# Tile orders of segments 0 and 3, the schedule around routing and scan, uneven shares of scan states per tile, and the last layer-norm statistic moved into the norm step

A Trainium2 kernel in raw Bass, reviewed for correctness before it was run.

## The reference

~~~python
import numpy as np
import jax
import jax.numpy as jnp
def _softmax(x, axis=-1):
    return jax.nn.softmax(x, axis=axis)
def _gelu(x):
    return jax.nn.gelu(x, approximate=True)
def _silu(x):
    return jax.nn.silu(x)
def _sigmoid(x):
    return jax.nn.sigmoid(x)
def _layernorm(x, axis=-1, eps=1e-05):
    m = jnp.mean(x, axis=axis, keepdims=True)
    v = jnp.var(x, axis=axis, keepdims=True)
    return (x - m) / jnp.sqrt(v + eps)
def _scatter_add(tgt, idx, src, axis=0):
    return tgt.at[idx].add(src)
def _segment_sum(src, seg, n):
    return jax.ops.segment_sum(src, seg, n)
kernel_name = 'mk_macaron_d1_jaxref_r8_2f255a'
def setup_inputs(seed: int=0):
    np.random.seed(seed)
    _w = jnp.asarray
    def _L0_attn_setup():
        import jax, jax.numpy as jnp
        import numpy as np
        D_INNER = 256
        D_STATE = 16
        key = jax.random.key(seed)
        k1, k2 = jax.random.split(key)
        B, L = (4, 256)
        x = jax.random.normal(k1, (B, L, D_INNER), dtype=jnp.float32)
        A_init = jnp.arange(1, D_STATE + 1, dtype=jnp.float32)
        A_log = jnp.log(jnp.broadcast_to(A_init[None, :], (D_INNER, D_STATE)))
        D = jnp.ones((D_INNER,), dtype=jnp.float32)
        fan_in = D_INNER
        bound = 1.0 / np.sqrt(fan_in)
        W_xproj = jax.random.uniform(k2, (D_INNER + 2 * D_STATE, D_INNER), minval=-bound, maxval=bound, dtype=jnp.float32)
        return {'x': x, 'A_log': A_log, 'D': D, 'W_xproj': W_xproj}
    _L0_attn_in = _L0_attn_setup()
    def _L0_ffn_setup():
        import jax, jax.numpy as jnp
        import numpy as np
        E, TOPK, H, I, NSH = (8, 2, 256, 640, 2)
        B, S = (2, 128)
        key = jax.random.key(seed)
        ks = jax.random.split(key, 8)
        sc = 0.02
        return {'x': jax.random.normal(ks[0], (B, S, H), dtype=jnp.float32), 'w_router': jax.random.normal(ks[1], (E, H), dtype=jnp.float32), 'wg': jax.random.normal(ks[2], (E, I, H), dtype=jnp.float32) * sc, 'wu': jax.random.normal(ks[3], (E, I, H), dtype=jnp.float32) * sc, 'wd': jax.random.normal(ks[4], (E, H, I), dtype=jnp.float32) * sc, 'sg': jax.random.normal(ks[5], (NSH, I, H), dtype=jnp.float32) * sc, 'su': jax.random.normal(ks[6], (NSH, I, H), dtype=jnp.float32) * sc, 'sd': jax.random.normal(ks[7], (NSH, H, I), dtype=jnp.float32) * sc}
    _L0_ffn_in = _L0_ffn_setup()
    _d = {'L0_attn_x': _L0_attn_in['x'], 'L0_attn_A_log': _L0_attn_in['A_log'], 'L0_attn_D': _L0_attn_in['D'], 'L0_attn_W_xproj': _L0_attn_in['W_xproj'], 'L0_ffn_w_router': _L0_ffn_in['w_router'], 'L0_ffn_wg': _L0_ffn_in['wg'], 'L0_ffn_wu': _L0_ffn_in['wu'], 'L0_ffn_wd': _L0_ffn_in['wd'], 'L0_ffn_sg': _L0_ffn_in['sg'], 'L0_ffn_su': _L0_ffn_in['su'], 'L0_ffn_sd': _L0_ffn_in['sd']}
    _x0 = _d['L0_attn_x']
    _d['L0_attn_x'] = jax.random.normal(jax.random.fold_in(jax.random.key(seed), 1), (4, 256, 256), dtype=_x0.dtype)
    del _x0
    return _d
def reference(L0_attn_x, L0_attn_A_log, L0_attn_D, L0_attn_W_xproj, L0_ffn_w_router, L0_ffn_wg, L0_ffn_wu, L0_ffn_wd, L0_ffn_sg, L0_ffn_su, L0_ffn_sd):
    def _L0_attn_ref(x, A_log, D, W_xproj):
        import jax, jax.numpy as jnp
        import numpy as np
        D_INNER = 256
        D_STATE = 16
        Bsz, L, Dm = x.shape
        N = A_log.shape[1]
        x_proj = jnp.einsum('bld,ed->ble', x, W_xproj)
        dt = jax.nn.softplus(x_proj[..., :Dm])
        B_ssm = x_proj[..., Dm:Dm + N]
        C_ssm = x_proj[..., Dm + N:]
        A = -jnp.exp(A_log)
        def step(h, inp):
            x_t, dt_t, B_t, C_t = inp
            A_bar = jnp.exp(dt_t[..., None] * A)
            B_bar = dt_t[..., None] * B_t[:, None, :]
            h = A_bar * h + B_bar * x_t[..., None]
            y_t = jnp.einsum('bdn,bn->bd', h, C_t) + D * x_t
            return (h, y_t)
        xs = (jnp.swapaxes(x, 0, 1), jnp.swapaxes(dt, 0, 1), jnp.swapaxes(B_ssm, 0, 1), jnp.swapaxes(C_ssm, 0, 1))
        h0 = jnp.zeros((Bsz, Dm, N), dtype=x.dtype)
        _, ys = jax.lax.scan(step, h0, xs)
        return jnp.swapaxes(ys, 0, 1)
    def _L0_ffn_ref(x, w_router, wg, wu, wd, sg, su, sd):
        import jax, jax.numpy as jnp
        import numpy as np
        E, TOPK, H, I, NSH = (8, 2, 256, 640, 2)
        B, S = (2, 128)
        b, s, h = x.shape
        xt = x.reshape(-1, h)
        T = xt.shape[0]
        logits = jnp.einsum('th,eh->te', xt.astype(jnp.float32), w_router.astype(jnp.float32))
        scores = jax.nn.sigmoid(logits)
        topk_w, topk_i = jax.lax.top_k(scores, TOPK)
        topk_w = topk_w / jnp.sum(topk_w, axis=-1, keepdims=True)
        comb = jnp.zeros((T, E), dtype=xt.dtype)
        comb = comb.at[jnp.arange(T)[:, None], topk_i].add(topk_w.astype(xt.dtype))
        gate = jax.nn.silu(jnp.einsum('th,eih->tei', xt, wg))
        up = jnp.einsum('th,eih->tei', xt, wu)
        expert_out = jnp.einsum('tei,ehi->teh', gate * up, wd)
        out = jnp.einsum('te,teh->th', comb, expert_out)
        sgate = jax.nn.silu(jnp.einsum('th,jih->tji', xt, sg))
        sup = jnp.einsum('th,jih->tji', xt, su)
        out = out + jnp.einsum('tji,jhi->th', sgate * sup, sd)
        return out.reshape(b, s, h)
    x = L0_attn_x
    x = x + 0.5 * _L0_ffn_ref(_layernorm(x, axis=-1), L0_ffn_w_router, L0_ffn_wg, L0_ffn_wu, L0_ffn_wd, L0_ffn_sg, L0_ffn_su, L0_ffn_sd)
    x = x + _L0_attn_ref(_layernorm(x, axis=-1), L0_attn_A_log, L0_attn_D, L0_attn_W_xproj)
    x = x + 0.5 * _L0_ffn_ref(_layernorm(x, axis=-1), L0_ffn_w_router, L0_ffn_wg, L0_ffn_wu, L0_ffn_wd, L0_ffn_sg, L0_ffn_su, L0_ffn_sd)
    return x
_drawn_inputs = setup_inputs
def setup_inputs(seed=0):
    import zlib
    import numpy as np
    out = dict(_drawn_inputs(seed))
    spreads = {'L0_attn_D': (1.0, 0.2)}
    factors = {'L0_ffn_w_router': 4.585, 'L0_ffn_wg': 3.966, 'L0_ffn_wu': 3.882, 'L0_ffn_wd': 3.939}
    for name, (base, spread) in spreads.items():
        noise = np.random.default_rng([zlib.crc32(name.encode()), seed]).standard_normal(out[name].shape)
        drawn = base * np.exp(spread * noise) if base else spread * noise
        out[name] = jnp.asarray(drawn.astype(out[name].dtype))
    for name, factor in factors.items():
        out[name] = (out[name] * factor).astype(out[name].dtype)
    return out
~~~

## The kernel before

This version passed the check below.

Parts that the change does not touch are left out, as marked.

~~~python
import concourse.bass as bass
from concourse import mybir
from contextlib import ExitStack
P = 128
B, L, H = 4, 256, 256
N = 16
E, I, NSH = 8, 640, 2
HALF = 512
TT = HALF // P
KC = H // P
IC = I // P
GU = 2 * I
NE = E + NSH
XE = H + 2 * N
WHOLE = 5
GROUP = 32
MIXED = [(5, 5, 5), (0, 0, 2), (1, 1, 3), (6, 6, 7)]
MT = len(MIXED)
STATIC0 = WHOLE * P
FREE0 = STATIC0 + MT * 3 * GROUP
OWN = [g for tile in MIXED for g in tile]
ROOM = [(P if e < WHOLE else 0) + GROUP * OWN.count(e) for e in range(E)]
GROUPS_MAX = 30
OVER_MAX = GROUPS_MAX - MT
ROWS = -(-(FREE0 + GROUPS_MAX * GROUP + P - GROUP) // P) * P
CLEARED = ROWS // P
OVER_ROW = FREE0 + MT * GROUP
OVER_CLEARED = (ROWS - OVER_ROW) // P
STEPS = 16
FILL = 12
BASE = [P * e if e < WHOLE else STATIC0 + GROUP * OWN.index(e) for e in range(E)]
STEP = [STATIC0 + GROUP * OWN.index(e) - P - P * e if e < WHOLE and e in OWN else 0 for e in range(E)]
OVER = [FREE0 - ROOM[e] - BASE[e] - STEP[e] for e in range(E)]
SHARED = [[("shared", E + k, t) for t in range(TT)] for k in range(NSH)]
ROUTED = [("whole", e, e) for e in range(WHOLE)] + [("mixed", None, m) for m in range(MT)]
ORDERS = [SHARED[0] + SHARED[1][:2] + ROUTED + SHARED[1][2:],
          SHARED[0] + SHARED[1][:1] + ROUTED + SHARED[1][1:],
          SHARED[0] + SHARED[1][:2] + ROUTED + SHARED[1][2:],
          SHARED[0] + ROUTED + SHARED[1]]
SEGS = len(ORDERS)
SEG_TILES = len(ORDERS[0])
TILES = SEGS * SEG_TILES
LIST = [tile for order in ORDERS for tile in order]
DIRECT = [set(range(TT + 2)), {0, 1}, {0, 1}, {j for j in range(SEG_TILES) if ORDERS[3][j][0] == "shared"}]
def kind_of(n):
    return LIST[n][0]
def expert_of(n):
    return LIST[n][1]
def index_of(n):
    return LIST[n][2]
def routed(n):
    return kind_of(n) != "shared"
def segment(n):
    return n // SEG_TILES
def first_routed(s):
# ... lines 56 to 61 left out
    return sum(1 for m in range(n + 1) if loaded(m))
def first_shared_load(s):
    some = [n for n in range(s * SEG_TILES, (s + 1) * SEG_TILES) if loaded(n) and not routed(n)]
    return some[0] if some else None
def mixed_upto(n):
    return sum(1 for m in range(n + 1) if kind_of(m) == "mixed")
def moves(n, q, which):
    return sum(2 if kind_of(m) == "mixed" else 1 for m in range(n + 1) if m % 2 == q and which(m))
def half_states(first, n, part):
    a = PER_TILE * (n - first) - 1
    a, b = (a, a + 2) if part == 0 else (a + 2, a + PER_TILE)
    if n == first:
        a, b = (0, 0) if part == 0 else (0, 2)
    return range(a, b)
def slot_loads(h, m):
    return h * len(range(m % SLOTS, N, SLOTS)) + m // SLOTS + 1
HALVES = KC * N
PER_TILE = 3
SLOTS = 3
S1, S2, S3 = SEG_TILES, 2 * SEG_TILES, 3 * SEG_TILES
SCHEDULE = [
    ("N1", "P", 0), ("N2", "P", 0), ("T", "P", 0), ("R1", 0), ("start",), ("R2", 0), ("S", 0, 0), ("S", 0, 1),
    ("tiles", 0, 6), ("N1", "P", 1), ("N2", "P", 1), ("tiles", 6, 8), ("T", "P", 1), ("tiles", 8, 9), ("R1", 1),
    ("scored", 9, 1), ("second", 9), ("R2", 1), ("S", 1, 0), ("S", 1, 1), ("tiles", 10, S1 - 2), ("O", 0), ("G", 0),
    ("tiles", S1 - 2, S1 - 1), ("C", 0, 0, 2), ("tiles", S1 - 1, S1), ("C", 0, 2, 3), ("first", S1), ("C", 0, 3, TT),
    ("N1", "A", 0), ("second", S1), ("N2", "A", 0), ("first", S1 + 1), ("T", "A", 0), ("second", S1 + 1), ("X1", 0),
    ("scan", S1 + 2, S1 + 13, 0), ("first", S1 + 13), ("Y", 0), ("N1", "P", 2), ("N2", "P", 2), ("second", S1 + 13),
    ("O", 1), ("G", 1), ("first", S1 + 14), ("T", "P", 2), ("second", S1 + 14), ("R1", 2),
    ("scored", S1 + 15, 2), ("second", S1 + 15), ("R2", 2), ("S", 2, 0), ("tiles", S2 - 1, S2), ("C", 1, 0, TT), ("N1", "A", 1),
    ("S", 2, 1), ("tiles", S2, S2 + 1), ("N2", "A", 1), ("first", S2 + 1), ("T", "A", 1), ("second", S2 + 1), ("X1", 1),
    ("scan", S2 + 2, S2 + 13, 1), ("first", S2 + 13), ("Y", 1), ("N1", "P", 3), ("N2", "P", 3), ("second", S2 + 13),
    ("first", S2 + 14), ("T", "P", 3), ("second", S2 + 14), ("O", 2), ("R1", 3),
    ("scored", S2 + 15, 3), ("second", S2 + 15), ("R2", 3), ("S", 3, 0), ("S", 3, 1), ("G", 2),
    ("tiles", S2 + 16, S3 + 6), ("C", 2, 0, TT), ("tiles", S3 + 6, S3 + 13), ("O", 3), ("G", 3),
    ("tiles", S3 + 13, TILES - 2), ("C", 3, 0, 2), ("first", TILES - 2), ("C", 3, 2, TT), ("second", TILES - 2),
    ("tiles", TILES - 1, TILES),
]
def last_ahead_of_overflow(s):
    last = None
    for step in SCHEDULE:
        if step[0] in ("tiles", "scan"):
            last = step[2] - 1
        elif step[0] == "second":
            last = step[1]
        elif step == ("O", s):
            return last
NORM = {key: k for k, key in enumerate(x[1:] for x in SCHEDULE if x[0] == "N1")}
def build(nc, x_in, alog_in, d_in, wx_in, wr_in, wg_in, wu_in, wd_in, sg_in, su_in, sd_in,
# ... lines 110 to 112 left out
    ALU = mybir.AluOpType
    ACT = mybir.ActivationFunctionType
    AX = mybir.AxisListType
    xg_dram = [nc.dram_tensor(f"xg_rows{s}", [TT * P + ROWS, H], fp32, kind="Internal").ap() for s in range(2)]
    yg_dram = [nc.dram_tensor(f"yg_rows{s}", [ROWS, H], fp32, kind="Internal").ap() for s in range(2)]
    bc_dram = nc.dram_tensor("bc_rows", [2, 2 * N, HALF], fp32, kind="Internal").ap()
    ctx = ExitStack()
    with ctx:
        def sb(name, shape, dt=fp32):
            return ctx.enter_context(nc.sbuf_tensor(name, shape, dt))
        def sem(name):
            return ctx.enter_context(nc.semaphore(name))
# ... lines 125 to 189 left out
        ps = ctx.enter_context(nc.psum_tensor("ps", [P, 8 * 512], fp32))
# ... lines 191 to 261 left out
        s_y = [sem(f"s_y{k}") for k in range(2)]
        s_fin = sem("s_fin")
        s_none = sem("s_none")
        s_odone = sem("s_odone")
        over_sems = ("oxg", "otr", "oxt", "ogu", "otanh", "oa", "oh", "ohp", "oht", "odn", "oev", "oy")
        s_o = [{name: sem(f"s_{name}{s}") for name in over_sems} for s in range(SEGS)]
        N_CST = 6
        N_SC = 2 * TT * 16
        EARLY = (E + 1, 0)
        LATE = {3: (1, 2), 4: (3, 4), 5: (5,), 6: (6,), 7: (7,)}
        def weights_of(e):
            g, u, d, k = (wg_in, wu_in, wd_in, e) if e < E else (sg_in, su_in, sd_in, e - E)
            return ((w_gu4[:, e, :, 0:I], g[k]), (w_gu4[:, e, :, I:GU], u[k]), (w_dn4[:, e, :, :], d[k]))
        block = ctx.enter_context(nc.Block())
        @block.sync
        def _(sp):
            sp.dma_start(xres[:, 0:TT, :], x_in[0:HALF, :].rearrange("(t p) h -> p t h", p=P)).then_inc(s_xin, 16)
            for dst, src in ((ident[:, :], ident_in), (wr[:, :, :], wr_in), (keys[:, :, :], keys_in),
                             (upper[:, :], upper_in), (slots[:, :], slots_in), (plan[:, :], plan_in)):
                sp.dma_start(dst, src).then_inc(s_cst, 16)
            for k, (dst, src) in enumerate(weights_of(E)):
                sp.dma_start(dst, src).then_inc(s_w[E][k], 16)
            sp.wait_ge(s_zero, 1)
            sp.dma_start(xg_dram[0][TT * P:TT * P + CLEARED * P, :].rearrange("(p a) h -> p a h", p=P),
                         zeros.rearrange("p (a h) -> p a h", a=1).to_broadcast([P, CLEARED, H])
                         ).then_inc(s_clr[0], 16)
            for dst, src in ((aneg[:, :], alog_in), (dpar[:, :], d_in), (wx[:, :, :], wx_in)):
                sp.dma_start(dst, src).then_inc(s_par, 16)
            sp.dma_start(xres[:, TT:, :], x_in[HALF:, :].rearrange("(t p) h -> p t h", p=P)).then_inc(s_xin2, 16)
            def load_weights(e):
                for k, (dst, src) in enumerate(weights_of(e)):
                    sp.dma_start(dst, src).then_inc(s_w[e][k], 16)
            def load_rows(n):
                q, m, rows = n % 2, index_of(n), xg_dram[segment(n) % 2]
                if kind_of(n) == "mixed":
                    a, b = TT * P + FREE0 + m * GROUP, TT * P + STATIC0 + m * 3 * GROUP
                    sp.dma_start(xg[0:GROUP, q, :], rows[a:a + GROUP, :]).then_inc(s_xg[q], 16)
                    sp.dma_start(xg[GROUP:P, q, :], rows[b:b + 3 * GROUP, :]).then_inc(s_xg[q], 16)
                else:
                    a = m * P if kind_of(n) == "shared" else (TT + m) * P
                    sp.dma_start(xg[:, q, :], rows[a:a + P, :]).then_inc(s_xg[q], 16)
            def store_rows(n):
                q, m, rows = n % 2, index_of(n), yg_dram[segment(n) % 2]
                if segment(n) >= 2 and n == first_routed(segment(n)):
                    sp.wait_ge(s_comb, TT * (segment(n) - 1))
                sp.wait_ge(s_ev, n + 1)
                if kind_of(n) == "mixed":
                    a, b = FREE0 + m * GROUP, STATIC0 + m * 3 * GROUP
                    sp.dma_start(rows[a:a + GROUP, :], ob[0:GROUP, q, :]).then_inc(s_y[q], 16)
                    sp.dma_start(rows[b:b + 3 * GROUP, :], ob[GROUP:P, q, :]).then_inc(s_y[q], 16)
                else:
                    sp.dma_start(rows[m * P:(m + 1) * P, :], ob[:, q, :]).then_inc(s_y[q], 16)
# ... lines 314 to 332 left out
            def load_bc(h, m):
                sp.dma_start(bcs[m % SLOTS], bc_dram[h].rearrange("(c m) t -> m c t", c=2)[m:m + 1]
                             .to_broadcast([P, 2, HALF])).then_inc(s_bcl[m % SLOTS], 16)
            def states(first, n, part, h):
                for g in half_states(first, n, part):
                    m = g // KC + SLOTS
# ... lines 339 to 399 left out
        def _(pe):
# ... lines 401 to 414 left out
            def gate_up_mixed(n, free, c0, c1):
# ... lines 416 to 427 left out
                return last
            def gate_up(n, free, c0, c1):
                return gate_up_mixed(n, free, c0 * P, c1 * P) if kind_of(n) == "mixed" else gate_up_fixed(n, c0, c1)
            def down_fixed(n):
# ... lines 432 to 468 left out
            def rows_of(n):
                if n + 2 < TILES and loaded(n + 2):
                    pe.wait_ge(s_xg[n % 2], 16 * moves(n + 2, n % 2, loaded))
                    turn_rows(xg[:, n % 2, :], rows_turned(n % 2)).then_inc(s_tr, 1)
            def rest_of_gate_up(n):
                if n < TILES:
                    if n > 1:
                        pe.wait_ge(s_ev, n - 1)
                    gate_up(n, free[n], 8, 2 * IC).then_inc(s_up, 1)
            def turn_logits(s):
                pe.wait_ge(s_lgc, s + 1)
                nc.tensor.transpose(bank6[:, P:2 * P], turned_logits, ident[:, :]).then_inc(s_lg, 1)
                held[:] = [(s_neg, s + 1)]
            def first(n, router=None):
                q = n % 2
                if n + 1 < TILES:
                    first_use(n + 1, 0)
                    first_use(n + 1, 1)
                    if loaded(n + 1):
                        pe.wait_ge(s_xtc, turned(n + 1))
                    free[n + 1] = free_expert(segment(n + 1), index_of(n + 1)) if kind_of(n + 1) == "mixed" else None
                    gate_up(n + 1, free[n + 1], 0, 4)
                if router is not None:
                    turn_logits(router)
                if kind_of(n) == "mixed":
                    pe.wait_ge(s_h, n + 1)
                    turn_hidden(hb[:, q, :], hidden_turned(q)).then_inc(s_tr6, 1)
                    rows_of(n)
                if n + 1 < TILES:
                    gate_up(n + 1, free[n + 1], 4, 8).then_inc(s_gate, 1)
                rest_of_gate_up(n + 1)
            def second(n):
                first_use(n, 2)
                if kind_of(n) == "mixed":
# ... lines 503 to 553 left out
            for step in SCHEDULE:
                kind = step[0]
                if kind == "T":
                    k = NORM[step[1:]]
                    banks_free()
                    for t in range(TT):
                        pe.wait_ge(s_xn, TT * k + t + 1)
                        for d in range(KC):
                            at = (t // 2 * 4 + d * 2 + t % 2) * P
                            last = nc.tensor.transpose(both_banks[:, at:at + P],
                                                       xn[step[1]][:, t, d * P:(d + 1) * P], ident[:, :])
                        if t % 2 == 1:
                            last.then_inc(s_xnp, 1)
                    held[:] = [(s_xnt, 2 * (k + 1))]
                elif kind == "R1":
                    s = step[1]
                    pe.wait_ge(s_xnt, 2 * (NORM["P", s] + 1))
                    for d in range(KC):
                        for t in range(TT):
                            last = nc.tensor.matmul(bank6[t * GROUP:(t + 1) * GROUP, 0:P], wr[:, d, :],
                                                    xnt[:, d, t * P:(t + 1) * P], start=(d == 0), stop=(d == KC - 1))
                    last.then_inc(s_lg, 1)
                    held[:] = []
                elif kind == "R2":
                    s = step[1]
                    pe.wait_ge(s_oh, s + 1)
                    banks_free()
                    flat = both[:, :, :].rearrange("p t e -> p (t e)")
                    nc.tensor.matmul(bank7[:, 0:TT * E], upper[:, :], flat, start=True, stop=True)
                    nc.tensor.matmul(bank7[:, TT * E:2 * TT * E], ones[:, :], flat, start=True,
                                     stop=True).then_inc(s_rk, 1)
                    held[:] = [(s_rkc, s + 1)]
                elif kind == "start":
                    weights_in(E, 0)
                    weights_in(E, 1)
                    gate_up(0, None, 0, 4)
                    turn_logits(0)
                    gate_up(0, None, 4, 8).then_inc(s_gate, 1)
                    gate_up(0, None, 8, 2 * IC).then_inc(s_up, 1)
                elif kind == "X1":
                    h = step[1]
                    pe.wait_ge(s_xnt, 2 * (NORM["A", h] + 1))
                    banks_free()
                    for d in range(KC):
                        for t in range(TT):
                            last = nc.tensor.matmul(bank7[t * 2 * N:(t + 1) * 2 * N, 0:P], wx[:, d, H:XE],
                                                    xnt[:, d, t * P:(t + 1) * P], start=(d == 0), stop=(d == KC - 1))
                    last.then_inc(s_bcp, 1)
                    for o in range(KC):
                        if o == KC - 1:
                            pe.wait_ge(s_bcs, h + 1)
                        for d in range(KC):
                            last = nc.tensor.matmul(both_banks[:, o * HALF:(o + 1) * HALF],
                                                    wx[:, d, o * P:(o + 1) * P], xnt[:, d, :],
                                                    start=(d == 0), stop=(d == KC - 1))
                        last.then_inc(s_dtr, 1)
                    held[:] = [(s_dt, KC * (h + 1))]
                elif kind == "Y":
# ... lines 612 to 614 left out
                    for t in range(TT):
# ... lines 616 to 618 left out
                        if t % 2 == 1:
                            last.then_inc(s_yt, 1)
                    held[:] = [(s_yadd, h + 1)]
                elif kind in ("tiles", "scan"):
                    for n in range(step[1], step[2]):
                        body(n)
                elif kind == "first":
                    first(step[1])
                elif kind == "scored":
                    first(step[1], step[2])
                elif kind == "second":
                    second(step[1])
                elif kind == "O":
                    overflow(step[1])
        @block.scalar
        def _(act):
            chain = [0]
            def link(ins):
                chain[0] += 1
                ins.then_inc(s_ach, 1)
                act.wait_ge(s_ach, chain[0])
            def tanh(n):
                p = n % 2
                act.wait_ge(s_gate, n + 1)
                nc.scalar.activation(hb[:, p, :], gup(p)[:, 0:I], ACT.Tanh, scale=0.5).then_inc(s_tanh, 1)
            def first(n):
# ... lines 645 to 650 left out
                if n + 1 < TILES:
                    if n > 0:
                        act.wait_ge(s_dn, n)
                    tanh(n + 1)
            def second(n):
                q = n % 2
                if n + 2 < TILES and loaded(n + 2):
# ... lines 658 to 660 left out
                if routed(n):
# ... lines 662 to 665 left out
                    nc.scalar.activation(ob[:, q, :], outp(q), ACT.Copy).then_inc(s_ev, 1)
            def clear(dst, count, done):
                act.dma_start(dst.rearrange("(p a) h -> p a h", p=P),
                              zeros.rearrange("p (a h) -> p a h", a=1).to_broadcast([P, count, H])).then_inc(done, 16)
            def send_late(n):
                for e in LATE.get(n, ()):
                    for k, (dst, src) in enumerate(weights_of(e)):
                        act.dma_start(dst, src).then_inc(s_w[e][k], 16)
                if n == 9:
                    act.wait_ge(s_zero, 1)
# ... lines 676 to 683 left out
            def overflow(s):
# ... lines 685 to 711 left out
                act.sem_inc(s_odone, 1)
            def states(first, n, part, h):
                for g in half_states(first, n, part):
                    m, d = g // KC, g % KC
# ... lines 716 to 726 left out
                    nc.scalar.activation(bank[:, :, 1:L], dt[:, d, :].rearrange("p (b t) -> p b t", b=2)[:, :, 1:L],
                                         ACT.Exp, scale=aneg[:, d * N + m:d * N + m + 1]).then_inc(s_ab, 1)
            def exponentials(s):
                act.wait_ge(s_neg, s + 1)
                nc.scalar.activation(ex[:, :, :], ex[:, :, :], ACT.Exp).then_inc(s_ex, 1)
            nc.scalar.preload_act_table_set("exp_and_others")
            for step in SCHEDULE:
                kind = step[0]
                if kind == "T":
                    for b in range(2):
                        act.wait_ge(s_xnp, 2 * NORM[step[1:]] + b + 1)
                        ins = nc.scalar.activation(xnt[:, :, b * 2 * P:(b + 1) * 2 * P],
                                                   state_banks[:, b, :].rearrange("p (d t) -> p d t", d=KC), ACT.Copy)
                        ins.then_inc(s_xnt, 1)
                elif kind == "start":
                    exponentials(0)
                    tanh(0)
                elif kind == "R2" and step[1] == 1:
                    act.wait_ge(s_par, 48)
                    nc.scalar.activation(aneg[:, :], aneg[:, :], ACT.Exp).then_inc(s_alog, 1)
                elif kind == "X1":
                    h = step[1]
                    nc.scalar.preload_act_table_set("natural_log_exp_and_others")
                    for d in range(KC):
                        act.wait_ge(s_dtr, KC * h + d + 1)
                        link(nc.scalar.activation(dt[:, d, :], state_banks[:, d, :], ACT.Abs))
                        link(nc.scalar.activation(dt[:, d, :], dt[:, d, :], ACT.Exp, scale=-1.0))
# ... lines 754 to 759 left out
                    start, last, h = step[1:]
                    for n in range(start, last):
                        states(start, n, 0, h)
                        body(n)
                        states(start, n, 1, h)
                elif kind == "first":
                    first(step[1])
                elif kind == "scored":
                    exponentials(step[2])
                    first(step[1])
                elif kind == "second":
                    second(step[1])
                    send_late(step[1])
                elif kind == "O":
                    overflow(step[1])
        @block.gpsimd
        def _(pool):
            nc.gpsimd.memset(mhalf[:, :], -0.5).then_inc(s_ones, 1)
            pool.wait_ge(s_ones, 2)
            for step in SCHEDULE:
                kind = step[0]
                if kind == "N1":
                    pool.wait_ge(s_var, NORM[step[1:]] + 1)
                    nc.gpsimd.tensor_tensor(rs[:, :], ve[:, :], mhalf[:, :], ALU.pow).then_inc(s_pow, 1)
                elif kind == "N2":
                    if step[1] == "P" and first_shared_load(step[2]) is not None:
                        s = step[2]
                        pool.wait_ge(s_xn, TT * (NORM["P", s] + 1))
                        if s >= 2:
                            pool.wait_ge(s_tr, turned((s - 1) * SEG_TILES - 1))
                        pool.dma_start(xg_dram[s % 2][0:HALF, :].rearrange("(t p) h -> p t h", p=P),
                                       xn["P"]).then_inc(s_rows[s], 16)
                elif kind == "S":
# ... lines 793 to 801 left out
                    for t in range(part * (TT // 2), (part + 1) * (TT // 2)):
                        for j in range(2):
                            nc.gpsimd.indirect_dma_start(
                                out=xg_dram[s % 2],
                                out_offset=bass.IndirectOffsetOnAxis(ap=pos[:, s, j, t:t + 1], axis=0),
                                in_=xn["P"][:, t, :], in_offset=None).then_inc(s_sc[s], 16)
                elif kind == "G":
                    s = step[1]
# ... lines 810 to 832 left out
                elif kind == "scan":
                    h = step[3]
                    def input_of(g):
# ... lines 836 to 839 left out
                        nc.gpsimd.tensor_tensor(bx[:, d, :], dtx[:, d, :], bcs[m % SLOTS][:, 0, :],
                                                ALU.mult).then_inc(s_bx, 1)
                    for g in range(KC):
                        pool.wait_ge(s_dtx, KC * h + g + 1)
                        input_of(g)
                    for g in range(HALVES):
# ... lines 846 to 851 left out
                        pool.wait_ge(s_acc, HALVES * h + max(g - KC + 1, 0))
                        nc.gpsimd.tensor_tensor(xnt[:, d, :], xnt[:, d, :], hh[:, d, :], ALU.add).then_inc(s_acc, 1)
        @block.vector
        def _(dve):
# ... lines 856 to 860 left out
            def over_e(ap):
                return ap.rearrange("p (t a) -> p t a", a=1).to_broadcast([P, TT, E])
            def over_t(ap, count=TT):
                return ap.rearrange("p (a e) -> p a e", a=1).to_broadcast([P, count, E])
            def hidden(n):
# ... lines 866 to 868 left out
                nc.vector.scalar_tensor_tensor(out=h, in0=h, scalar=1.0, in1=gup(p)[:, 0:I],
                                               op0=ALU.add, op1=ALU.mult).then_inc(s_a, 1)
                dve.wait_ge(s_a, n + 1)
                dve.wait_ge(s_up, n + 1)
                nc.vector.tensor_tensor(h, h, gup(p)[:, I:GU], ALU.mult).then_inc(s_h, 1)
            def first(n):
                if n + 1 < TILES:
                    hidden(n + 1)
            def second(n):
                q = n % 2
                if not routed(n):
                    x = xres[:, segment(n) % 2 * TT + index_of(n), :]
                    dve.wait_ge(s_dn, n + 1)
                    nc.vector.scalar_tensor_tensor(out=x, in0=outp(q), scalar=0.25, in1=x,
                                                   op0=ALU.mult, op1=ALU.add).then_inc(s_ev, 1)
            def body(n):
                first(n)
                second(n)
            def overflow(s):
# ... lines 888 to 890 left out
                with dve.If(more > 0):
                    with dve.Fori(0, OVER_MAX) as i:
                        with dve.If(more > i):
                            dve.wait_ge(o["otanh"], i + 1)
                            nc.vector.scalar_tensor_tensor(out=hb_o, in0=hb_o, scalar=1.0, in1=gup(q)[:, 0:I],
                                                           op0=ALU.add, op1=ALU.mult).then_inc(o["oa"], 1)
                            dve.wait_ge(o["oa"], i + 1)
                            nc.vector.tensor_tensor(hb_o, hb_o, gup(q)[:, I:GU], ALU.mult).then_inc(o["oh"], 1)
                        with dve.Else():
                            dve.sem_inc(s_none, 1)
# ... lines 901 to 903 left out
            def states(those, h):
                for g in those:
# ... lines 906 to 908 left out
                    nc.vector.tensor_tensor_scan(state_banks[:, d, :], state_banks[:, d, :], bx[:, d, :], 0.0,
                                                 ALU.mult, ALU.add).then_inc(s_scan, 1)
                    dve.wait_ge(s_scan, HALVES * h + g + 1)
                    if m > 0:
                        dve.wait_ge(s_acc, HALVES * h + g - KC + 1)
                    nc.vector.tensor_tensor(hh[:, d, :], state_banks[:, d, :], bcs[m % SLOTS][:, 1, :],
                                            ALU.mult).then_inc(s_hc, 1)
            def variance(k, kind, half):
                src = xres[:, half * TT:(half + 1) * TT, :]
                if kind == "P":
                    for t in range(TT):
                        ins = nc.vector.bn_stats(st[:, t, :], src[:, t, :])
                    link(ins)
                for t in range(TT):
                    ins = nc.vector.bn_aggr(mv[:, t, :], st[:, t, :])
                link(ins)
                nc.vector.tensor_scalar(ve[:, :], mv[:, :, 1], 1e-5, None, ALU.add).then_inc(s_var, 1)
            def norm(k, kind, half):
                src = xres[:, half * TT:(half + 1) * TT, :]
                dve.wait_ge(s_pow, k + 1)
                link(nc.vector.tensor_tensor(rt[:, :], rs[:, :], rs[:, :], ALU.mult))
                link(nc.vector.tensor_tensor(rt[:, :], rt[:, :], ve[:, :], ALU.mult))
                link(nc.vector.tensor_scalar(rt[:, :], rt[:, :], -0.5, 1.5, ALU.mult, ALU.add))
# ... lines 932 to 935 left out
                for t in range(TT):
                    nc.vector.tensor_scalar(xn[kind][:, t, :], src[:, t, :], mv[:, t, 0:1], rt[:, t:t + 1],
                                                  ALU.subtract, ALU.mult).then_inc(s_xn, 1)
            def copy_logits(s):
                dve.wait_ge(s_lg, 2 * s + 1)
                nc.vector.tensor_copy(turned_logits, bank6[:, 0:P]).then_inc(s_lgc, 1)
            def route_scores(s):
                dve.wait_ge(s_cst, 16 * N_CST)
                dve.wait_ge(s_lg, 2 * s + 2)
                logits = bank6[:, P:2 * P].rearrange("p (t e) -> p t e", t=TT)
                nc.vector.tensor_scalar(ex[:, :, :], logits[:, :, 0:E], -1.0, 88.0, ALU.mult, ALU.min).then_inc(s_neg, 1)
                dve.wait_ge(s_ex, s + 1)
                link(nc.vector.tensor_scalar(sc[:, :, :], ex[:, :, :], 1.0, None, ALU.add))
                link(nc.vector.reciprocal(sc[:, :, :], sc[:, :, :]))
                for top, one in ((m1, one1), (m2, one2)):
# ... lines 951 to 955 left out
                    if one is one1:
                        link(nc.vector.scalar_tensor_tensor(out=sc[:, :, :], in0=one[:, :, :], scalar=-2.0,
                                                            in1=sc[:, :, :], op0=ALU.mult, op1=ALU.add))
                nc.vector.tensor_tensor(both[:, :, :], one1[:, :, :], one2[:, :, :], ALU.add).then_inc(s_oh, 1)
                link(nc.vector.tensor_tensor(kk[:, :], m1[:, :], m2[:, :], ALU.add))
                link(nc.vector.reciprocal(kk[:, :], kk[:, :]))
                link(nc.vector.tensor_scalar(kk[:, :], kk[:, :], 0.25, None, ALU.mult))
                nc.vector.tensor_tensor(wgt[:, s, 0, :], m1[:, :], kk[:, :], ALU.mult)
                link(nc.vector.tensor_tensor(wgt[:, s, 1, :], m2[:, :], kk[:, :], ALU.mult))
            def route_rows(s):
                dve.wait_ge(s_rk, s + 1)
                nc.vector.tensor_copy(eq[:, :, :].rearrange("p t e -> p (t e)"), bank7[:, 0:TT * E])
                nc.vector.tensor_copy(tot[:, :, :].rearrange("p t e -> p (t e)"),
                                      bank7[:, TT * E:2 * TT * E]).then_inc(s_rkc, 1)
                dve.wait_ge(s_rkc, s + 1)
                for t in range(TT):
                    link(nc.vector.tensor_tensor(pre[:, t + 1, :], pre[:, t, :], tot[:, t, :], ALU.add))
# ... lines 973 to 994 left out
                nc.vector.tensor_scalar(pos[:, s, 0, :], m1[:, :], float(TT * P), None, ALU.add)
                nc.vector.tensor_scalar(pos[:, s, 1, :], m2[:, :], float(TT * P), None, ALU.add).then_inc(s_dest, 1)
                nc.vector.tensor_copy(ypos[:, s, 0, :], m1[:, :])
                nc.vector.tensor_copy(ypos[:, s, 1, :], m2[:, :])
# ... lines 999 to 1003 left out
                nc.vector.tensor_scalar(table[0:1, s % 2 * GROUPS_MAX:(s % 2 + 1) * GROUPS_MAX], tf[0:1, :],
                                        float(E - 1), None, ALU.min).then_inc(s_pos, 1)
            def combine(s, t0, t1):
                x = xres[:, s % 2 * TT:(s % 2 + 1) * TT, :]
# ... lines 1008 to 1011 left out
                                                             scalar=wgt[:, s, j, t:t + 1], in1=x[:, t, :],
                                                             op0=ALU.mult, op1=ALU.add)
                        if j == 0 and t > t0 and s < 2:
                            link(nc.vector.bn_stats(st[:, t - 1, :], x[:, t - 1, :]))
                        elif j == 0:
                            link(ins)
                        else:
                            ins.then_inc(s_comb, 1)
                            dve.wait_ge(s_comb, TT * s + t + 1)
                if s < 2:
                    link(nc.vector.bn_stats(st[:, t1 - 1, :], x[:, t1 - 1, :]))
            nc.vector.memset(zeros, 0.0).then_inc(s_zero, 1)
            nc.vector.memset(pre[:, 0, :], 0.0).then_inc(s_boot, 1)
            link(nc.vector.memset(ones[:, :], 1.0))
            nc.vector.memset(rt[:, :], 0.0).then_inc(s_boot, 1)
            dve.wait_ge(s_boot, 2)
            nc.vector.memset(rt[:, :], 0.0).then_inc(s_ones, 1)
            dve.wait_ge(s_xin, 16)
            dve.wait_ge(s_ones, 2)
            done = 0
            for step in SCHEDULE:
                kind = step[0]
                if kind == "N1":
                    if step[1:] == ("P", 1):
                        dve.wait_ge(s_xin2, 16)
                    if step[1] == "A":
                        dve.wait_ge(s_ev, (step[2] + 1) * SEG_TILES)
                    variance(NORM[step[1:]], step[1], step[2] % 2)
                elif kind == "N2":
                    norm(NORM[step[1:]], step[1], step[2] % 2)
                elif kind == "R1":
                    copy_logits(step[1])
                elif kind == "R2":
                    route_rows(step[1])
                    if step[1] == 1:
                        dve.wait_ge(s_alog, 1)
                        nc.vector.tensor_scalar(aneg[:, :], aneg[:, :], -1.0, None, ALU.mult).then_inc(s_aneg, 1)
                        dve.wait_ge(s_aneg, 1)
                elif kind == "start":
                    route_scores(0)
                    hidden(0)
                elif kind == "C":
                    dve.wait_ge(s_ev, done)
                    combine(*step[1:])
                elif kind == "X1":
                    h = step[1]
                    dve.wait_ge(s_bcp, h + 1)
                    nc.vector.tensor_copy(hh[:, 0, 0:P], bank7[:, 0:P]).then_inc(s_bcs, 1)
                    for d in range(KC):
                        dve.wait_ge(s_lnp, KC * h + d + 1)
                        nc.vector.scalar_tensor_tensor(out=dt[:, d, :], in0=state_banks[:, d, :], scalar=0.0,
                                                       in1=dt[:, d, :], op0=ALU.max, op1=ALU.add).then_inc(s_dt, 1)
                        dve.wait_ge(s_dt, KC * h + d + 1)
                        dve.wait_ge(s_xnt, 2 * (NORM["A", h] + 1))
                        nc.vector.tensor_tensor(dtx[:, d, :], dt[:, d, :], xnt[:, d, :], ALU.mult).then_inc(s_dtx, 1)
                elif kind == "Y":
                    h = step[1]
# ... lines 1069 to 1084 left out
                        states(ahead, h)
                        body(n)
                        states(behind, h)
                    done = last
                elif kind == "first":
                    first(step[1])
                elif kind == "scored":
                    route_scores(step[2])
                    first(step[1])
                elif kind == "second":
                    second(step[1])
                    done = step[1] + 1
                elif kind == "O":
                    overflow(step[1])
def kernel(L0_attn_x, L0_attn_A_log, L0_attn_D, L0_attn_W_xproj, L0_ffn_w_router, L0_ffn_wg, L0_ffn_wu,
           L0_ffn_wd, L0_ffn_sg, L0_ffn_su, L0_ffn_sd):
    import numpy as np
    import concourse.bacc as bacc
    from concourse.bass_utils import run_bass_kernel_spmd
# ... lines 1104 to 1125 left out
    args = [nc.dram_tensor("in_" + k, v.shape, mybir.dt.from_np(v.dtype), kind="ExternalInput").ap() for k, v in ins.items()]
    out = nc.dram_tensor("out", (B * L, H), mybir.dt.float32, kind="ExternalOutput").ap()
# ... lines 1128 to 1131 left out
~~~

## The change

The change keeps the tensor engine busier around the serial routing and scan phases. The first expert tile starts once half of the transposed rows are ready. The logit matmuls of segment 0 run inside the `start` step, and the rank matmuls sit between pieces of the next tile's gate/up work in a new `ranked` step. Segments 0 and 3 keep three shared tiles for after the routed ones, so they cover the overflow, gather and combine. Each scan is spread over twelve tiles by a `SHARES` table, and the first one starts a tile earlier.

~~~diff
--- before.py
+++ after.py
@@ -32,17 +32,17 @@
 STEP = [STATIC0 + GROUP * OWN.index(e) - P - P * e if e < WHOLE and e in OWN else 0 for e in range(E)]
 OVER = [FREE0 - ROOM[e] - BASE[e] - STEP[e] for e in range(E)]
 SHARED = [[("shared", E + k, t) for t in range(TT)] for k in range(NSH)]
 ROUTED = [("whole", e, e) for e in range(WHOLE)] + [("mixed", None, m) for m in range(MT)]
-ORDERS = [SHARED[0] + SHARED[1][:2] + ROUTED + SHARED[1][2:],
+ORDERS = [SHARED[0] + SHARED[1][:1] + ROUTED + SHARED[1][1:],
           SHARED[0] + SHARED[1][:1] + ROUTED + SHARED[1][1:],
           SHARED[0] + SHARED[1][:2] + ROUTED + SHARED[1][2:],
-          SHARED[0] + ROUTED + SHARED[1]]
+          SHARED[0] + SHARED[1][:1] + ROUTED + SHARED[1][1:]]
 SEGS = len(ORDERS)
 SEG_TILES = len(ORDERS[0])
 TILES = SEGS * SEG_TILES
 LIST = [tile for order in ORDERS for tile in order]
-DIRECT = [set(range(TT + 2)), {0, 1}, {0, 1}, {j for j in range(SEG_TILES) if ORDERS[3][j][0] == "shared"}]
+DIRECT = [set(range(TT + 1)), {0, 1}, {0, 1}, {j for j in range(SEG_TILES) if ORDERS[3][j][0] == "shared"}]
 def kind_of(n):
     return LIST[n][0]
 def expert_of(n):
     return LIST[n][1]
@@ -67,35 +67,34 @@
     return sum(1 for m in range(n + 1) if kind_of(m) == "mixed")
 def moves(n, q, which):
     return sum(2 if kind_of(m) == "mixed" else 1 for m in range(n + 1) if m % 2 == q and which(m))
 def half_states(first, n, part):
-    a = PER_TILE * (n - first) - 1
-    a, b = (a, a + 2) if part == 0 else (a + 2, a + PER_TILE)
-    if n == first:
-        a, b = (0, 0) if part == 0 else (0, 2)
-    return range(a, b)
+    share = SHARES[segment(first) - 1]
+    a, count = sum(share[:n - first]), share[n - first]
+    ahead = 0 if n == first else count - 1
+    return range(a, a + ahead) if part == 0 else range(a + ahead, a + count)
 def slot_loads(h, m):
     return h * len(range(m % SLOTS, N, SLOTS)) + m // SLOTS + 1
 HALVES = KC * N
-PER_TILE = 3
+SHARES = [[2, 2, 3, 2, 3, 3, 2, 3, 3, 3, 3, 3], [2, 2, 3, 2, 3, 3, 2, 3, 3, 3, 3, 3]]
 SLOTS = 3
 S1, S2, S3 = SEG_TILES, 2 * SEG_TILES, 3 * SEG_TILES
 SCHEDULE = [
-    ("N1", "P", 0), ("N2", "P", 0), ("T", "P", 0), ("R1", 0), ("start",), ("R2", 0), ("S", 0, 0), ("S", 0, 1),
-    ("tiles", 0, 6), ("N1", "P", 1), ("N2", "P", 1), ("tiles", 6, 8), ("T", "P", 1), ("tiles", 8, 9), ("R1", 1),
-    ("scored", 9, 1), ("second", 9), ("R2", 1), ("S", 1, 0), ("S", 1, 1), ("tiles", 10, S1 - 2), ("O", 0), ("G", 0),
-    ("tiles", S1 - 2, S1 - 1), ("C", 0, 0, 2), ("tiles", S1 - 1, S1), ("C", 0, 2, 3), ("first", S1), ("C", 0, 3, TT),
-    ("N1", "A", 0), ("second", S1), ("N2", "A", 0), ("first", S1 + 1), ("T", "A", 0), ("second", S1 + 1), ("X1", 0),
-    ("scan", S1 + 2, S1 + 13, 0), ("first", S1 + 13), ("Y", 0), ("N1", "P", 2), ("N2", "P", 2), ("second", S1 + 13),
+    ("N1", "P", 0), ("N2", "P", 0), ("T", "P", 0), ("start",), ("ranked", 0, 0), ("S", 0, 0), ("S", 0, 1),
+    ("second", 0), ("tiles", 1, 6), ("N1", "P", 1), ("N2", "P", 1), ("tiles", 6, 8), ("T", "P", 1), ("tiles", 8, 9), ("R1", 1),
+    ("scored", 9, 1), ("second", 9), ("ranked", 10, 1), ("decay",), ("S", 1, 0), ("S", 1, 1),
+    ("second", 10), ("tiles", 11, S1 - 3), ("O", 0), ("G", 0),
+    ("tiles", S1 - 3, S1 - 2), ("C", 0, 0, 2), ("tiles", S1 - 2, S1 - 1), ("C", 0, 2, 3), ("first", S1 - 1),
+    ("C", 0, 3, TT), ("second", S1 - 1), ("N1", "A", 0), ("N2", "A", 0), ("first", S1), ("T", "A", 0), ("second", S1),
+    ("X1", 0), ("scan", S1 + 1, S1 + 13, 0), ("first", S1 + 13), ("Y", 0), ("N1", "P", 2), ("N2", "P", 2), ("second", S1 + 13),
     ("O", 1), ("G", 1), ("first", S1 + 14), ("T", "P", 2), ("second", S1 + 14), ("R1", 2),
-    ("scored", S1 + 15, 2), ("second", S1 + 15), ("R2", 2), ("S", 2, 0), ("tiles", S2 - 1, S2), ("C", 1, 0, TT), ("N1", "A", 1),
+    ("scored", S1 + 15, 2), ("second", S1 + 15), ("ranked", S2 - 1, 2), ("S", 2, 0), ("second", S2 - 1), ("C", 1, 0, TT), ("N1", "A", 1),
     ("S", 2, 1), ("tiles", S2, S2 + 1), ("N2", "A", 1), ("first", S2 + 1), ("T", "A", 1), ("second", S2 + 1), ("X1", 1),
-    ("scan", S2 + 2, S2 + 13, 1), ("first", S2 + 13), ("Y", 1), ("N1", "P", 3), ("N2", "P", 3), ("second", S2 + 13),
-    ("first", S2 + 14), ("T", "P", 3), ("second", S2 + 14), ("O", 2), ("R1", 3),
-    ("scored", S2 + 15, 3), ("second", S2 + 15), ("R2", 3), ("S", 3, 0), ("S", 3, 1), ("G", 2),
-    ("tiles", S2 + 16, S3 + 6), ("C", 2, 0, TT), ("tiles", S3 + 6, S3 + 13), ("O", 3), ("G", 3),
-    ("tiles", S3 + 13, TILES - 2), ("C", 3, 0, 2), ("first", TILES - 2), ("C", 3, 2, TT), ("second", TILES - 2),
-    ("tiles", TILES - 1, TILES),
+    ("scan", S2 + 2, S2 + 14, 1), ("first", S2 + 14), ("Y", 1), ("N1", "P", 3), ("N2", "P", 3), ("second", S2 + 14),
+    ("first", S2 + 15), ("T", "P", 3), ("second", S2 + 15), ("O", 2), ("R1", 3),
+    ("scored", S2 + 16, 3), ("second", S2 + 16), ("ranked", S3, 3), ("S", 3, 0), ("S", 3, 1), ("G", 2),
+    ("second", S3), ("tiles", S3 + 1, S3 + 7), ("C", 2, 0, TT), ("tiles", S3 + 7, S3 + 14), ("O", 3), ("G", 3),
+    ("tiles", S3 + 14, TILES - 1), ("C", 3, 0, 2), ("first", TILES - 1), ("C", 3, 2, TT), ("second", TILES - 1),
 ]
 def last_ahead_of_overflow(s):
     last = None
     for step in SCHEDULE:
@@ -267,9 +266,9 @@
         s_o = [{name: sem(f"s_{name}{s}") for name in over_sems} for s in range(SEGS)]
         N_CST = 6
         N_SC = 2 * TT * 16
         EARLY = (E + 1, 0)
-        LATE = {3: (1, 2), 4: (3, 4), 5: (5,), 6: (6,), 7: (7,)}
+        LATE = {3: (1, 2), 4: (3, 4), 5: (5, 6), 6: (7,)}
         def weights_of(e):
             g, u, d, k = (wg_in, wu_in, wd_in, e) if e < E else (sg_in, su_in, sd_in, e - E)
             return ((w_gu4[:, e, :, 0:I], g[k]), (w_gu4[:, e, :, I:GU], u[k]), (w_dn4[:, e, :, :], d[k]))
         block = ctx.enter_context(nc.Block())
@@ -474,13 +473,29 @@
                 if n < TILES:
                     if n > 1:
                         pe.wait_ge(s_ev, n - 1)
                     gate_up(n, free[n], 8, 2 * IC).then_inc(s_up, 1)
+            def score(s):
+                pe.wait_ge(s_xnt, 2 * (NORM["P", s] + 1))
+                for d in range(KC):
+                    for t in range(TT):
+                        last = nc.tensor.matmul(bank6[t * GROUP:(t + 1) * GROUP, 0:P], wr[:, d, :],
+                                                xnt[:, d, t * P:(t + 1) * P], start=(d == 0), stop=(d == KC - 1))
+                last.then_inc(s_lg, 1)
+                held[:] = []
+            def rank(s):
+                pe.wait_ge(s_oh, s + 1)
+                banks_free()
+                flat = both[:, :, :].rearrange("p t e -> p (t e)")
+                nc.tensor.matmul(bank7[:, 0:TT * E], upper[:, :], flat, start=True, stop=True)
+                nc.tensor.matmul(bank7[:, TT * E:2 * TT * E], ones[:, :], flat, start=True,
+                                 stop=True).then_inc(s_rk, 1)
+                held[:] = [(s_rkc, s + 1)]
             def turn_logits(s):
                 pe.wait_ge(s_lgc, s + 1)
                 nc.tensor.transpose(bank6[:, P:2 * P], turned_logits, ident[:, :]).then_inc(s_lg, 1)
                 held[:] = [(s_neg, s + 1)]
-            def first(n, router=None):
+            def first(n, router=None, ranks=None):
                 q = n % 2
                 if n + 1 < TILES:
                     first_use(n + 1, 0)
                     first_use(n + 1, 1)
@@ -489,8 +504,10 @@
                     free[n + 1] = free_expert(segment(n + 1), index_of(n + 1)) if kind_of(n + 1) == "mixed" else None
                     gate_up(n + 1, free[n + 1], 0, 4)
                 if router is not None:
                     turn_logits(router)
+                if ranks is not None:
+                    rank(ranks)
                 if kind_of(n) == "mixed":
                     pe.wait_ge(s_h, n + 1)
                     turn_hidden(hb[:, q, :], hidden_turned(q)).then_inc(s_tr6, 1)
                     rows_of(n)
@@ -565,31 +582,18 @@
                         if t % 2 == 1:
                             last.then_inc(s_xnp, 1)
                     held[:] = [(s_xnt, 2 * (k + 1))]
                 elif kind == "R1":
-                    s = step[1]
-                    pe.wait_ge(s_xnt, 2 * (NORM["P", s] + 1))
-                    for d in range(KC):
-                        for t in range(TT):
-                            last = nc.tensor.matmul(bank6[t * GROUP:(t + 1) * GROUP, 0:P], wr[:, d, :],
-                                                    xnt[:, d, t * P:(t + 1) * P], start=(d == 0), stop=(d == KC - 1))
-                    last.then_inc(s_lg, 1)
-                    held[:] = []
-                elif kind == "R2":
-                    s = step[1]
-                    pe.wait_ge(s_oh, s + 1)
-                    banks_free()
-                    flat = both[:, :, :].rearrange("p t e -> p (t e)")
-                    nc.tensor.matmul(bank7[:, 0:TT * E], upper[:, :], flat, start=True, stop=True)
-                    nc.tensor.matmul(bank7[:, TT * E:2 * TT * E], ones[:, :], flat, start=True,
-                                     stop=True).then_inc(s_rk, 1)
-                    held[:] = [(s_rkc, s + 1)]
+                    score(step[1])
                 elif kind == "start":
                     weights_in(E, 0)
                     weights_in(E, 1)
-                    gate_up(0, None, 0, 4)
+                    pe.wait_ge(s_xnt, 2 * NORM["P", 0] + 1)
+                    gate_up(0, None, 0, 2)
+                    score(0)
+                    gate_up(0, None, 2, 6)
                     turn_logits(0)
-                    gate_up(0, None, 4, 8).then_inc(s_gate, 1)
+                    gate_up(0, None, 6, 8).then_inc(s_gate, 1)
                     gate_up(0, None, 8, 2 * IC).then_inc(s_up, 1)
                 elif kind == "X1":
                     h = step[1]
                     pe.wait_ge(s_xnt, 2 * (NORM["A", h] + 1))
@@ -624,9 +628,11 @@
                         body(n)
                 elif kind == "first":
                     first(step[1])
                 elif kind == "scored":
-                    first(step[1], step[2])
+                    first(step[1], router=step[2])
+                elif kind == "ranked":
+                    first(step[1], ranks=step[2])
                 elif kind == "second":
                     second(step[1])
                 elif kind == "O":
                     overflow(step[1])
@@ -740,9 +746,9 @@
                         ins.then_inc(s_xnt, 1)
                 elif kind == "start":
                     exponentials(0)
                     tanh(0)
-                elif kind == "R2" and step[1] == 1:
+                elif kind == "decay":
                     act.wait_ge(s_par, 48)
                     nc.scalar.activation(aneg[:, :], aneg[:, :], ACT.Exp).then_inc(s_alog, 1)
                 elif kind == "X1":
                     h = step[1]
@@ -765,8 +771,10 @@
                 elif kind == "first":
                     first(step[1])
                 elif kind == "scored":
                     exponentials(step[2])
+                    first(step[1])
+                elif kind == "ranked":
                     first(step[1])
                 elif kind == "second":
                     second(step[1])
                     send_late(step[1])
@@ -918,8 +926,10 @@
                 if kind == "P":
                     for t in range(TT):
                         ins = nc.vector.bn_stats(st[:, t, :], src[:, t, :])
                     link(ins)
+                else:
+                    link(nc.vector.bn_stats(st[:, TT - 1, :], src[:, TT - 1, :]))
                 for t in range(TT):
                     ins = nc.vector.bn_aggr(mv[:, t, :], st[:, t, :])
                 link(ins)
                 nc.vector.tensor_scalar(ve[:, :], mv[:, :, 1], 1e-5, None, ALU.add).then_inc(s_var, 1)
@@ -1017,9 +1027,9 @@
                             link(ins)
                         else:
                             ins.then_inc(s_comb, 1)
                             dve.wait_ge(s_comb, TT * s + t + 1)
-                if s < 2:
+                if s < 2 and t1 < TT:
                     link(nc.vector.bn_stats(st[:, t1 - 1, :], x[:, t1 - 1, :]))
             nc.vector.memset(zeros, 0.0).then_inc(s_zero, 1)
             nc.vector.memset(pre[:, 0, :], 0.0).then_inc(s_boot, 1)
             link(nc.vector.memset(ones[:, :], 1.0))
@@ -1040,15 +1050,14 @@
                 elif kind == "N2":
                     norm(NORM[step[1:]], step[1], step[2] % 2)
                 elif kind == "R1":
                     copy_logits(step[1])
-                elif kind == "R2":
-                    route_rows(step[1])
-                    if step[1] == 1:
-                        dve.wait_ge(s_alog, 1)
-                        nc.vector.tensor_scalar(aneg[:, :], aneg[:, :], -1.0, None, ALU.mult).then_inc(s_aneg, 1)
-                        dve.wait_ge(s_aneg, 1)
+                elif kind == "decay":
+                    dve.wait_ge(s_alog, 1)
+                    nc.vector.tensor_scalar(aneg[:, :], aneg[:, :], -1.0, None, ALU.mult).then_inc(s_aneg, 1)
+                    dve.wait_ge(s_aneg, 1)
                 elif kind == "start":
+                    copy_logits(0)
                     route_scores(0)
                     hidden(0)
                 elif kind == "C":
                     dve.wait_ge(s_ev, done)
@@ -1090,8 +1099,11 @@
                     first(step[1])
                 elif kind == "scored":
                     route_scores(step[2])
                     first(step[1])
+                elif kind == "ranked":
+                    route_rows(step[2])
+                    first(step[1])
                 elif kind == "second":
                     second(step[1])
                     done = step[1] + 1
                 elif kind == "O":
~~~

## The check

The check is the build for the chip, then a run in the instruction-level simulator with its race detector on. The run must end, and the outputs must be finite and agree with the reference within bounds. The ways it can end:

A. it passes
B. a data race: two accesses to the same memory (SBUF, PSUM or DRAM) that nothing orders, a PSUM bank conflict among them
C. a semaphore race: a wait that different increments can meet, or an increment or clear that is not ordered with a wait and can change what the wait sees
D. deadlock or hang: instructions wait on each other for ever, whether the build finds the cycle, the simulator stops, or the run times out
E. NaN or inf turns up in an output or on the way
F. wrong values: finite, but they differ from the reference by more than the check allows
G. a read of memory that was never written or still holds another tile's data, or an access out of bounds
H. the build refuses the kernel: no space, an operand or instruction that the hardware rules do not allow, or a check of the builder such as low-precision accumulation
I. the chip stops the program with an error

## The review, before the run

`SEG_TILES` is 17, so S1, S2, S3 are 17, 34, 51 and there are 68 tiles. Expanding the new `SCHEDULE`, each tile gets exactly one first and one second part, in order, with gate/up 0 in `start`. The norm order stays P0, P1, A0, P2, A1, P3, so the counts built on `NORM` hold.

**Start.** The wait `2 * NORM["P", 0] + 1` is 1, meaning ACT has written `xnt[:, :, 0:256]`. Tile 0 reads token columns 0 to 127 only. `score(0)` then waits for 2, which also frees bank6 and bank7. `s_lg` still counts 2s+1 and 2s+2, and DVE now calls `copy_logits(0)` before `route_scores(0)`. The split 0–2, 2–6, 6–8 would cross a PSUM bank if it were one matmul. `gate_up_fixed` takes chunk numbers, and only mixed tiles turn `hb`, so fixed tiles appear to issue 128-column chunks. The body is not shown.

**Rank.** In `("ranked", 10, 1)` PE waits for `s_oh` 2, set by `route_scores(1)` at tile 9. DVE's `route_rows(1)` waits for `s_rk`, which PE raises before it needs the turned hidden rows of tile 10. `hidden(10)` already ran in `scored 9`, so there is no cycle. Tiles 0, 33 and 51 have the same shape. `held` passes from `s_neg` to `s_rkc` as before. `decay` runs on ACT and then DVE, through `s_alog`.

**xnt lifetime.** Segment 0 uses it directly for tiles 0–4; gate/up 4 issues in `first(3)`, before T P1. Segment 1 uses it for 17 and 18. Gate/up 18 issues in `first(S1)`, before T A0, and `s_xnp` orders ACT's overwrite behind it. Tile 19 is loaded, so a scan starting at 18 is safe. Segment 3 reads `xnt` directly for 51–55 and 65–67, and no later T overwrites it.

**Scan shares.** Both lists have 12 entries and sum to 32, which is `HALVES`. The scans cover 18–29 and 36–47, in segments 1 and 2, so the list indices are 0 and 1. Ranges are contiguous. At most two states come before a tile's body and one after (two on the first tile), as before, so waits two states back still find finished work.

**Statistics.** Tile 16 adds to block 3 after `("C", 0, 3, TT)`, so block 3's `bn_stats` must follow it. The new `else` in `variance` does that behind `s_ev >= 17`. Blocks 0–2 get theirs in `combine`; `t1 < TT` skips only the last. For half 1, C1 covers 0–2 and N1 A1 covers 3.

**Weights.** Experts 1–7 are each sent once by tile 6. All are issued before gate/up of mixed tile 10 in `first(9)`.

**s_ev.** ACT and DVE both raise it, but `rest_of_gate_up(n + 1)` waits for n before tile n's down matmul. The new 4→5 and 13→14 handovers stay ordered.

**Rows and gathers.** First routed tiles are 5, 22, 40 and 56, each behind its scatter in the schedule. O0, O1 and O3 still follow their segment's last mixed tile.

**Least trust.** Two places depend on code not shown.
- The final stores. Tiles 65–67 still carry blocks 1–3, so a wait of `TILES - TT + t + 1` on `s_ev` still fits. Block 2 is now finished by combine rather than by tile 66, so its store must also wait on `s_comb`. A store keyed to tile 64, now mixed, could hang.
- O2 now follows shared tile 49, whose output DVE drains instead of ACT. An overflow on that parity needs `s_ev` 50. This matters only if segment 2 really overflows.

A leftover use of `PER_TILE`, or SP handling keyed to removed steps, would also break, but nothing visible suggests either. Every visible count closes.

A 76%, B 7%, C 2%, D 7%, E 1%, F 3%, G 1%, H 3%, I 0%.

Forecast: A.

## The result

The version passed the check. It also gave the right result on a Trainium2 chip.

## Which parts matter

Each of these was run through the same check:

- the change without its part at lines 1021 to 1094 (from `if s < 2:`) of the kernel before: deadlocked ("DeadlockException: Deadlock detected! / simulate(): machine quiescent with 57 timeline(s) still parked — deadlock: /   core 0 I-4991: parked on SemWait { wait: SyncWait { sync_type: semaphore, id: 155, ant_name: Some("s_neg"), wait_mode: sem_ge_imm, wait_value: Some(1), wait_reg: None }, receive_overhead_ns: 8 }")

## Why

The run with a part left out settles the start of the kernel. By its line range, that part appears to hold the vector-engine pieces after `variance`: `t1 < TT`, `decay`, `copy_logits(0)` in `start`, and `ranked`. The new `SCHEDULE` has no `("R1", 0)`, so `start` must do that step's work on each engine that had a part in it.

On the tensor engine, `score(0)` raises `s_lg` to 1. Then `turn_logits(0)` stands at `pe.wait_ge(s_lgc, s + 1)`, and only after it does the transpose raise `s_lg` to 2. Without `copy_logits(0)`, the vector engine enters `route_scores(0)` and stands at `dve.wait_ge(s_lg, 2 * s + 2)`. The increment of `s_neg` comes after that wait, and the next `copy_logits` is at `("R1", 1)`, later still in its stream. So the tensor engine waits for a copy that lies behind the vector engine's wait, and the vector engine waits for a transpose that lies behind the tensor engine's wait. The scalar engine's `act.wait_ge(s_neg, s + 1)` in `exponentials(0)` hangs on both. The reported park on `s_neg` with value 1 fits that wait, though the message names no engine. The run stops at `start`, so it does not test the other pieces of the part one by one.

The remaining points rest on reading the code and on the pass.

**Half-ready rows.** `pe.wait_ge(s_xnt, 2 * NORM["P", 0] + 1)` asks for 1, which is the copy of columns 0 to 255 of `xnt`. Tile 0 is token block 0. Without this wait, its first matmuls would have nothing visible in front of them that orders them after the copy (not run).

**`ranked`.** `rank` waits for `s_oh`, which `route_scores` raises in the `start` or `scored` step ahead of it. At tile 10, the one mixed tile among the four, the vector engine has already issued `hidden(10)` in `scored 9`. So `pe.wait_ge(s_h, n + 1)` does not depend on the `route_rows(1)` that waits for `s_rk`.

**Lifetime of `xnt`.** Tiles 17 and 18 read it directly. Gate/up 18 is issued in `("first", S1)`, the step just before `("T", "A", 0)`. The scalar engine overwrites `xnt` only after `s_xnp`, which comes from transposes later in the tensor engine's stream. One step earlier for that `T`, and tile 18 could read the attention norm (not run).

**Statistics.** `("C", 0, 3, TT)` runs before `second(16)` adds the last shared output to block 3. The `else` branch of `variance`, behind `dve.wait_ge(s_ev, (step[2] + 1) * SEG_TILES)`, takes the statistic afterwards. Taking it only in `combine`, as before, would leave that output out of the mean and variance and give finite wrong values (not run). By contrast `t1 < TT` only saves a statistic that would be overwritten.

**Shares.** Each list of `SHARES` has 12 entries with sum 32, equal to `HALVES`, and each scan covers 12 tiles. `segment(first) - 1` gives 0 for tile 18 and 1 for tile 36. A sum other than 32 would no longer match the counts that use `HALVES * h`.

**Evictions.** `pe.wait_ge(s_ev, n - 1)`, reached with n + 1, holds tile n's down matmul until the first n evictions are in. The last tile has no such wait, but tiles 66 and 67 are both shared and evicted by the vector engine. The counter therefore stays ordered although two engines raise it.

The evidence does not show which left-out line carries the final stores, nor how `gate_up_fixed` cuts chunks 2 to 6, which straddle column 512. The pass shows only that both fit. Nor does it show whether segment 2 overflowed. O2 now follows shared tile 49, and that path may not have been taken.

## On a chip

The version also gave the right result on the chip, so what stays open is other data: nothing shown says whether the overflow loops under `dve.If(more > 0)` ran, in the simulator or on the chip. The new interleaving also relies on accumulation groups not clearing each other's written-bits. The Trainium skill's page "PSUM — Partial Sum Buffer" says the chip raises no error for that, and by the code `score` keeps its groups on four separate 32-partition quadrants.

## The review in hindsight

The forecast of a pass was right. The step that did most was the start item: "DVE now calls `copy_logits(0)` before `route_scores(0)`". The run with that part taken out deadlocks, and the parked wait on `s_neg` lies on the chain that this call feeds.

The check of `SHARES` (12 entries, sum 32, indices 0 and 1) and the point that block 3's `bn_stats` must follow tile 16 cover two other places that could have gone wrong.

One step was loose: "Tiles 0, 33 and 51 have the same shape." Only tile 10 is mixed, so only there does the turn of the hidden rows follow `rank`. The other three are simpler, and the conclusion stands.

The two places it trusted least, the final stores and O2, lie in lines left out. The pass clears the stores. O2 stays open unless segment 2 overflowed.

## What to carry to other kernels

When a step is merged into another in a schedule that every engine walks, check that each engine's branch took over its share. Here the version without these pieces of the vector engine's part deadlocked at the first wait that needed them. When work moves earlier, find the last reader of each buffer it overwrites and the last writer of each value it reads, and check that something orders the moved work after both; code order alone does not order two engines. For a table of shares, add up the entries and count them against the loop they feed.
